# A change to a kernel

A Trainium2 kernel in raw Bass. Each change is traced through the code before it is run; then its result is given, and at the end why.

## The inputs

From the reference program:

~~~python
kernel_name = 'mk_recurrent_d1_jaxref_r4_7fabcd'
_drawn_inputs = setup_inputs
def setup_inputs(seed: int=0):
    np.random.seed(seed)
    _w = jnp.asarray
    def _L0_attn_setup():
        import jax, jax.numpy as jnp
        import numpy as np
        B, S, D = (4, 512, 256)
        SCALE = 1.0 / np.sqrt(D)
        key = jax.random.key(seed)
        k1, k2, k3 = jax.random.split(key, 3)
        x = jax.random.normal(k1, (B, S, D), dtype=jnp.float32)
        bound = 1.0 / np.sqrt(D)
        W_qk = jax.random.uniform(k2, (D, D), minval=-bound, maxval=bound, dtype=jnp.float32)
        W_v = jax.random.uniform(k3, (D, D), minval=-bound, maxval=bound, dtype=jnp.float32)
        alibi_slope = jnp.full((1,), 0.5, dtype=jnp.float32)
        return {'x': x, 'W_qk': W_qk, 'W_v': W_v, 'alibi_slope': alibi_slope}
    _L0_attn_in = _L0_attn_setup()
    def _L0_ffn_setup():
        import math
        import jax, jax.numpy as jnp
        import numpy as np
        B, S, D, F, E = (8, 512, 256, 1024, 8)
        CAPACITY_FACTOR = 1.0
        key = jax.random.key(seed)
        k1, k2, k3, k4 = jax.random.split(key, 4)
        x = jax.random.normal(k1, (B, S, D), dtype=jnp.float32)
        Wr = jax.random.normal(k2, (D, E), dtype=jnp.float32) * (1.0 / math.sqrt(D))
        W1 = jax.random.normal(k3, (E, D, F), dtype=jnp.float32) * (1.0 / math.sqrt(D))
        W2 = jax.random.normal(k4, (E, F, D), dtype=jnp.float32) * (1.0 / math.sqrt(F))
        return {'x': x, 'Wr': Wr, 'W1': W1, 'W2': W2}
    _L0_ffn_in = _L0_ffn_setup()
    _d = {'L0_attn_x': _L0_attn_in['x'], 'L0_attn_W_qk': _L0_attn_in['W_qk'], 'L0_attn_W_v': _L0_attn_in['W_v'], 'L0_attn_alibi_slope': _L0_attn_in['alibi_slope'], 'L0_ffn_Wr': _L0_ffn_in['Wr'], 'L0_ffn_W1': _L0_ffn_in['W1'], 'L0_ffn_W2': _L0_ffn_in['W2']}
    _x0 = _d['L0_attn_x']
    _d['L0_attn_x'] = jax.random.normal(jax.random.fold_in(jax.random.key(seed), 1), (2, 2048, 256), dtype=_x0.dtype)
    del _x0
    return _d
def setup_inputs(seed=0):
    import zlib
    import numpy as np
    out = dict(_drawn_inputs(seed))
    spreads = {}
    factors = {'L0_attn_W_qk': 3.262}
    for name, (base, spread) in spreads.items():
        noise = np.random.default_rng([zlib.crc32(name.encode()), seed]).standard_normal(out[name].shape)
        drawn = base * np.exp(spread * noise) if base else spread * noise
        out[name] = jnp.asarray(drawn.astype(out[name].dtype))
    for name, factor in factors.items():
        out[name] = (out[name] * factor).astype(out[name].dtype)
    return out
~~~

## The kernel

This version passes the check below. Parts that the changes do not touch are left out, as marked.

~~~python
from contextlib import ExitStack
import concourse.bass as bass
from concourse import mybir
P = 128
B, S, D = 2, 2048, 256
E, F = 8, 1024
T = B * S
CAP = T // E
KD = D // P
NT = S // P
TILES = B * NT
GT = 4
GTOK = GT * P
NG = NT // GT
GROUPS = B * NG
NF = F // P
SJ = CAP // P
ROW = D + 8
PCOL, TCOL = 0, 1
# ... lines 20 to 22 left out
PIECES = WCOLS // PIECE
# ... lines 24 to 31 left out
EPS = 1e-5
HALVED = 6
# ... lines 34 to 39 stand in the diff
SPLIT_AT = {1: (0, 1), 2: (2,), 3: (3,), 4: (4,), 5: (5,), 6: (6, 7)}
MAX_AT = {2: (0, 1), 3: (2, 3), 4: (4, 5), 5: (6, 7)}
# ... lines 42 to 47 left out
AX = mybir.AxisListType
def chunks(t):
    return t % NT // GT + 1 if 0 <= t < TILES else 0
def chunk_no(t, c):
    return sum(chunks(k) for k in range(t)) + c
def chunk_blocks(t, c):
# ... lines 54 to 61 stand in the diff
        def sem(name):
            return ctx.enter_context(nc.semaphore(name))
        ident = sb("ident", [P, P])
        before = sb("before", [P, P], F16)
# ... lines 66 to 82 left out
        value_mul = sb("value_mul", [P, 1])
        logit_mul = sb("logit_mul", [P, 1])
        empty = sb("empty", [P, ROW])
        xg = [sb(f"xg{k}", [P, GT, D]) for k in range(2)]
        so = [sb(f"so{k}", [P, GT, D]) for k in range(2)]
        xn = sb("xn", [P, GT, D])
# ... lines 89 to 101 left out
        sqv = sb("sqv", [P, GT])
        newton = sb("newton", [P, GT])
# ... lines 104 to 109 stand in the diff
        logits = sb("logits", [P, GT, E])
        lmax = sb("lmax", [P, GT])
# ... lines 112 to 128 left out
        slot_idx = [sb(f"slot_idx{k}", [P, GT], U32) for k in range(NX)]
        taken = sb("taken", [P, E])
        token = sb("token", [P, GT])
        sc = sb("sc", [P, 2, S])
        cmin = sb("cmin", [P, 2, NG])
        rmin = sb("rmin", [P, 2])
        rinv = sb("rinv", [P, 2])
# ... lines 136 to 152 left out
        enote = [sb(f"enote{k}", [P, SJ, ROW - D]) for k in range(2)]
        pk = [sb(f"pk{k}", [P, SJ]) for k in range(2)]
        get_idx = [sb(f"get_idx{k}", [P, SJ], U32) for k in range(2)]
        put_idx = [sb(f"put_idx{k}", [P, SJ], U32) for k in range(2)]
        hid_h = sb("hid_h", [P, HB, CAP], F16)
        hid_l = sb("hid_l", [P, HB, CAP], F16)
        gate = sb("gate", [P, SJ, D])
        wall = gate.rearrange("p j d -> p (j d)")[:, 0:2 * P]
        back = [[backs[:, j, :] for j in range(SJ)],
                [xg[j // 2].rearrange("p g d -> p (g d)")[:, j % 2 * 2 * D:(j % 2 + 1) * 2 * D] for j in range(SJ)]]
        warm = sb("warm", [P, 1])
        bank = [ctx.enter_context(nc.psum_tensor(f"bank{k}", [P, 512], F32)) for k in range(8)]
        sc_ps, tr_ps, pv_ps, aux = bank[0:2], bank[2:4], bank[4:6], bank[6:8]
        small_turn, small_back = bank[1][0:3, 0:P], bank[6][:, 0:3]
        x_ps = [pv_ps[h][:, :].bitcast(F16) for h in range(2)]
        w_turn, w_back = aux[0][0:2, 0:P], aux[1][:, 0:2]
        y_ps = [[bank[2 + 2 * k + j // 2][:, j % 2 * D:(j % 2 + 1) * D] for j in range(SJ)] for k in range(2)]
# ... lines 170 to 173 left out
        out_first = [sem(f"out_first{k}") for k in range(2)]
        rows_x = [sem(f"rows_x{k}") for k in range(2)]
# ... lines 176 to 181 stand in the diff
        back_in = [sem(f"back_in{j}") for j in range(SJ)]
        out_put = [sem(f"out_put{j}") for j in range(SJ)]
# ... lines 184 to 194 left out
        ready = sem("ready")
# ... lines 196 to 202 left out
        xT_front = sem("xT_front")
        xT_rear = sem("xT_rear")
        xn_hi = sem("xn_hi")
        xn_lo = sem("xn_lo")
        aux_full = sem("aux_full")
        aux_read = sem("aux_read")
        hi_made = sem("hi_made")
# ... lines 210 to 215 left out
        score_read = sem("score_read")
        least_made = sem("least_made")
        exp_made = sem("exp_made")
        turned = sem("turned")
# ... lines 220 to 222 left out
        s_made = sem("s_made")
# ... lines 224 to 229 left out
        w_scaled = sem("w_scaled")
        w_hi = sem("w_hi")
        w_lo = sem("w_lo")
        idx_made = sem("idx_made")
        h_full = sem("h_full")
        h_hi = sem("h_hi")
        h_lo = sem("h_lo")
        y_full = sem("y_full")
# ... lines 238 to 278 stand in the diff
            return [slice(j, j + 1) for j in range(GT)] if g == 0 else [slice(0, GT)]
        def parts_to(g, j):
            return j + 1 if g == 0 else GT + g
        def turned_to(g):
            return ((g - 2) // NX + 1) * GT * 16
        def apart(eng):
            eng.sem_inc(passed, 1)
        @block.sync
        def _(sp):
            sp.dma_start(wsmall[:, 0], w_qk.rearrange("(k p) n -> p k n", p=P)).then_inc(small_in, 16)
            sp.dma_start(wsmall[:, 1], w_v.rearrange("(k p) n -> p k n", p=P)).then_inc(small_in, 16)
            sp.dma_start(wsmall[:, 2, :, 0:E], w_r.rearrange("(k p) n -> p k n", p=P)).then_inc(small_in, 16)
            sp.dma_start(slope_c[:, :], slope.rearrange("(o n) -> o n", o=1).partition_broadcast(P)
                         ).then_inc(slope_in, 16)
            def spread(e):
                sp.wait_ge(w_maxed, e + 1)
                sp.dma_start(tops[e, 0:2 * P].rearrange("(p m) -> p m", m=2), wmax[:, :]).then_inc(w_put, 16)
                sp.wait_ge(w_put, e * 16 + 16)
                sp.dma_start(wall[:, :], tops[e, 0:2 * P].partition_broadcast(P)).then_inc(w_spread, 16)
            def turn(g):
                at = key_slot(g // NG, g % NG)
                if g > NG:
                    sp.wait_ge(score_full, chunk_no(NT, 0))
                for j in range(GT):
                    sp.wait_ge(xn_lo, parts_to(g, j))
                    sp.dma_start_transpose(xT[:, at, j, :, :], halves[g % NX][:, j, :]).then_inc(xT_in[g % NX], 16)
# ... lines 305 to 315 left out
            def group_s(g):
                sp.wait_ge(s_made, g * GT + GT)
                sp.dma_start(rows_g[g][:, :, D:2 * D], so[g % 2][:, :, :]).then_inc(rows_s[g % 2], 16)
            def next_rows(e):
                k = e % 2
                if e >= 2:
                    sp.wait_ge(h_full, (e - 1) * NF)
                    sp.wait_ge(idx_made, e - 1)
                sp.dma_start(enote[k][:, :, :], slots_e[e][:, :, D:ROW]).then_inc(enote_in[k], 16)
                sp.dma_start_transpose(xeT[k][:, :, :], slots_r[e]).then_inc(xeT_in[k], 16)
            def next_weights(e):
                k = e % 2
                sp.wait_ge(w_lo, (e - 1) * 2 * PIECES)
                sp.dma_start(wraw[k][:, :, :], w_k[e]).then_inc(w_in[k], 16)
            sp.wait_ge(small_in, 48)
# ... lines 331 to 366 stand in the diff
            count = [0]
            def step(ins):
                count[0] += 1
                ins.then_inc(pool_step, 1)
# ... lines 371 to 374 left out
            g_.memset(empty[:, D + TCOL:D + TCOL + 1], NOWHERE).then_inc(consts_made, 1)
# ... lines 376 to 396 left out
            def inverse(g):
# ... lines 398 to 409 left out
                g_.tensor_tensor(rstd[k][:, :], newton[:, :], rec[:, :], ALU.mult).then_inc(rstd_made, 1)
            def normed(g):
                pool.wait_ge(rstd_made, g + 1)
                pool.wait_ge(xn_lo, parts_to(g - 1, GT - 1))
                for j in range(GT):
                    last = g_.tensor_scalar(xn[:, j, :], xg[g % 2][:, j, :], mv[g % 2][:, j, 0:1],
# ... lines 416 to 422 stand in the diff
                step(g_.tensor_tensor(taken[:, :], counts[:, GT, :], taken[:, :], ALU.add))
                step(g_.tensor_tensor(placed[:, :, :], place[:, :, :], chosen[:, :, :], ALU.mult))
                settle()
                step(g_.tensor_tensor(sum4[:, :, :], placed[:, :, 0:4], placed[:, :, 4:8], ALU.add))
# ... lines 427 to 447 left out
            for g in range(GROUPS):
# ... lines 449 to 465 left out
                for j in range(GT):
                    g_.indirect_dma_start(
                        slots[:, :], bass.IndirectOffsetOnAxis(ap=slot_idx[k][:, j:j + 1], axis=0),
                        xnr[k][:, j, :], None, bounds_check=T - 1, oob_is_err=False).then_inc(slots_out[k], 16)
            def fetch(e, k, j):
                g_.indirect_dma_start(
# ... lines 472 to 480 stand in the diff
            def put(e, k, j):
                pool.wait_ge(done_made, e * SJ + j + 1 + SJ)
# ... lines 483 to 489 stand in the diff
                pool.sem_inc(put_over, 1)
            def expert(e, k):
                if e:
                    put_landed(e - 1)
                for j in range(SJ):
# ... lines 495 to 514 stand in the diff
        def _(dve):
            v = nc.vector
            count = [0]
            def step(ins):
                count[0] += 1
                ins.then_inc(dve_step, 1)
                dve.wait_ge(dve_step, count[0])
            def norm_stats(g, tiles):
                k = g % 2
                dve.wait_ge(x_in[k], (g // 2 + 1) * 16)
                for j in tiles:
                    last = v.bn_stats(stats[:, j, :], xg[k][:, j, :])
                step(last)
            def norm_var(g):
                if g >= 2:
                    dve.wait_ge(xn_made, parts_to(g - 2, GT - 1))
                for j in range(GT):
                    last = v.bn_aggr(mv[g % 2][:, j, :], stats[:, j, :])
                step(last)
                v.tensor_scalar(var[g % 2][:, :], mv[g % 2][:, :, 1], EPS, None, ALU.add).then_inc(var_made, 1)
# ... lines 535 to 587 left out
            def value_weights():
# ... lines 589 to 591 left out
                for k in range(KD):
                    dve.wait_ge(small_hi, 3 + k)
                    last = v.scalar_tensor_tensor(wvr_l[:, k, 0:D], tr_ps[k][:, 0:D], small_up[:, 1:2],
                                                  wvr_h[:, k, 0:D], ALU.mult, ALU.subtract)
                last.then_inc(values_ready, 1)
            def bias_table():
                dve.wait_ge(bias_raw, 1)
                dve.wait_ge(slope_in, 16)
                v.tensor_scalar(bias[:, :], bias[:, :], slope_c[:, 0:1], bias_mul[:, 0:1], ALU.mult, ALU.mult
                                ).then_inc(bias_made, 1)
            def unit(g, n):
# ... lines 603 to 612 stand in the diff
                elif n < RANK:
                    j = n - VAL
                    v.scalar_tensor_tensor(v_l[:, at, j, :], a[:, 0:D], ACC_DOWN, v_h[:, at, j, 0:D],
                                           ALU.mult, ALU.subtract)
                    v.tensor_scalar(logits[:, j, :], a[:, D:D + E], logit_mul[:, 0:1], None, ALU.mult
                                    ).then_inc(aux_read, 1)
# ... lines 619 to 624 left out
            def choose(g, u):
# ... lines 626 to 639 left out
                step(v.tensor_reduce(lsum[:, :], lexp[:, :, :], AX.X, ALU.add))
                v.reciprocal(note[g % NX][:, :, PCOL], lsum[:, :]).then_inc(prob_set, 1)
            def score(t, c):
# ... lines 643 to 649 stand in the diff
                if c == chunks(t) - 1:
                    dve.wait_ge(score_read, n + 1)
                    if c:
                        v.tensor_reduce(rmin[:, k:k + 1], cmin[:, k, 0:c + 1], AX.X, ALU.min
                                        ).then_inc(least_made, 1)
                    else:
                        dve.sem_inc(least_made, 1)
            def low(t, c):
# ... lines 658 to 660 left out
                v.scalar_tensor_tensor(pT_l[:, t % 2, cols], tr_ps[n % 2][:, 0:w], P_UP, pT_h[:, t % 2, cols],
                                       ALU.mult, ALU.subtract).then_inc(pT_lo, 1)
            def finish(t):
# ... lines 664 to 669 stand in the diff
                                ALU.mult, ALU.mult).then_inc(s_made, 1)
            def largest(buf, q):
                m, cols = piece(q)
                last = v.tensor_reduce(pmax[:, m, q % PIECES:q % PIECES + 1], buf[:, m, cols], AX.X, ALU.max,
# ... lines 674 to 681 left out
            def scale(e, k):
# ... lines 683 to 689 left out
                v.tensor_scalar(ymul[k][:, :], wdn[:, 0:1], wdn[:, 1:2], 1.0 / X_UP, ALU.mult, ALU.mult
                                ).then_inc(w_scaled, 1)
            def split_low(buf, e, k, q):
                m, cols = piece(q)
                dve.wait_ge(w_hi, e * 2 * PIECES + q + 1)
                v.scalar_tensor_tensor(w_l[k][:, m, cols], buf[:, m, cols], wup[k][:, m:m + 1], w_h[k][:, m, cols],
                                       ALU.mult, ALU.subtract).then_inc(w_lo, 1)
            def take_rows(e):
                k = e % 2
                dve.wait_ge(enote_in[k], e // 2 * 16 + 16)
                dve.wait_ge(w_scaled, e + 1)
# ... lines 701 to 707 stand in the diff
                v.scalar_tensor_tensor(hid_l[:, f % HB, :], sc_ps[f % 2][:, :], 0.0, hid_h[:, f % HB, :],
                                       ALU.max, ALU.subtract).then_inc(h_lo, 1)
# ... lines 710 to 717 left out
            for n in range(RANK):
# ... lines 719 to 721 left out
                if n == VAL:
                    dve.wait_ge(masked, 1)
                    score(0, 0)
                    for j in range(GT):
                        normed(1, j)
# ... lines 727 to 751 stand in the diff
                if t == FIRST_SCALE:
                    scale(0, 0)
                for q in share(FIRST_SPLIT, t):
                    split_low(raw, 0, 0, q)
# ... lines 756 to 772 stand in the diff
                            repeat_top(e + 1)
                        if f == min(SPLIT_AT):
                            scale(e + 1, o)
                        for q in SPLIT_AT.get(f, ()):
                            split_low(wraw[o], e + 1, o, q)
                    if far:
                        if f == min(MAX_AT):
                            dve.wait_ge(w_in[k], e // 2 * 16 + (48 if k else 16))
                        for q in MAX_AT.get(f, ()):
# ... lines 782 to 794 stand in the diff
            act.dma_start(xg[0][:, :, :], x_g[0]).then_inc(x_in[0], 16)
            act.dma_start(xg[1][:, :, :], x_g[1]).then_inc(x_in[1], 16)
            act.wait_ge(consts_made, 1)
            act.wait_ge(small_in, 48)
            act.dma_start(slots.rearrange("(k p) r -> p k r", p=P),
                          empty[:, :].unsqueeze(1).to_broadcast([P, T // P, ROW])).then_inc(slots_empty, 16)
            def split(g):
                k = g % NX
                if g >= NX:
                    act.wait_ge(slots_out[k], g // NX * GT * 16)
                    if g - NX < 2:
                        act.wait_ge(x_turned, (g - NX) * 2 + 2)
                    else:
                        act.wait_ge(xT_in[k], turned_to(g - NX))
                for j in parts(g):
                    act.wait_ge(xn_made, parts_to(g, j.start))
                    a_.activation(xn_h[k][:, j, :], xn[:, j, :], ACT.Copy, scale=X_UP).then_inc(xn_hi, 1)
            def unit(g, n):
                if n == RANK:
                    return
# ... lines 815 to 821 stand in the diff
                    a_.activation(qT_h[g % 2][:, n - QRY, :], a[:, :], ACT.Copy, scale=ACC_DOWN).then_inc(hi_made, 1)
                else:
                    a_.activation(v_h[:, at, n - VAL, 0:D], a[:, 0:D], ACT.Copy, scale=ACC_DOWN).then_inc(hi_made, 1)
                    if n == RANK - 1:
                        act.wait_ge(below_made, g + 1)
                        a_.activation(lexp[:, :, :], below[:, :, :], ACT.Exp).then_inc(lexp_made, 1)
            def probs(t, cs):
                k = t % 2
                act.wait_ge(least_made, t + 1)
                for c in cs:
                    cols = slice(c * GTOK, c * GTOK + chunk_blocks(t, c) * P)
                    a_.activation(sc[:, k, cols], sc[:, k, cols], ACT.Exp, bias=least(t), scale=-1.0
                                  ).then_inc(exp_made, 1)
# ... lines 835 to 857 left out
            def front(g):
                act.wait_ge(x_turned, 2 * g + 1)
                a_.activation(xT[:, g, 0:2, :, :].rearrange("p j k t -> p (j k t)"), x_ps[0][:, :], ACT.Copy
                              ).then_inc(xT_front, 1)
            split(0)
            small_highs()
            for n in range(RANK):
                unit(0, n)
                if n == VAL:
                    probs(0, range(1))
# ... lines 868 to 884 stand in the diff
            a_.activation(warm[:, :], empty[:, 0:1], ACT.Silu)
            for f in range(LEAD):
                hidden(f, f)
            def expert(e):
                k, o, more = e % 2, 1 - e % 2, e + 1 < E
                for f in range(NF):
                    if more or f + LEAD < NF:
                        hidden(e * NF + f + LEAD, f + LEAD)
# ... lines 893 to 905 stand in the diff
                pe.matmul(ps, a_h, b_h, start=first, stop=False, skip_group_check=shared)
# ... lines 907 to 927 stand in the diff
                                       xT[:, at, :, d, :], xT[:, at, :, KD + d, :], d == 0, d == KD - 1)
                elif n < RANK:
                    if u == VAL:
                        pe.wait_ge(values_ready, 1)
                    j = n - VAL
                    for d in range(KD):
                        last = product(a[:, 0:D + E], xT[:, at, j, d, :], xT[:, at, j, KD + d, :],
                                       wvr_h[:, d, :], wvr_l[:, d, :], d == 0, d == KD - 1)
                else:
# ... lines 937 to 943 left out
                    for j in range(GT):
                        last = pe.matmul(a[:, GT * E:GT * E + E], ones[:, :], chosen[:, j, :], start=False,
                                         stop=j == GT - 1, skip_group_check=True)
                last.then_inc(aux_full, 1)
            def score(t, c):
# ... lines 949 to 960 stand in the diff
                n = chunk_no(t, c)
                pe.wait_ge(exp_made, n + 1)
                if n >= 2:
                    pe.wait_ge(pT_lo, n - 1)
                for q in range(chunk_blocks(t, c)):
                    col = c * GTOK + q * P
                    last = pe.transpose(tr_ps[n % 2][:, q * P:(q + 1) * P], sc[:, t % 2, col:col + P], ident[:, :])
                last.then_inc(turned, 1)
            def values(t, c):
# ... lines 970 to 976 stand in the diff
                    kb = c * GT + q
                    rows_ = slice(kb * P, (kb + 1) * P)
                    pe.matmul(pv_ps[t % 2][:, 0:D + 1], pT_h[:, t % 2, rows_], v_h[:, at, q, 0:D + 1],
                              start=kb == 0, stop=False)
                    pe.matmul(pv_ps[t % 2][:, 0:D], pT_h[:, t % 2, rows_], v_l[:, at, q, :], start=False, stop=False)
                    last = pe.matmul(pv_ps[t % 2][:, 0:D + 1], pT_l[:, t % 2, rows_], v_h[:, at, q, 0:D + 1],
                                     start=False, stop=kb == t % NT)
                if c == chunks(t) - 1:
                    last.then_inc(pv_full, 1)
            def up(e, f, k, first=False):
# ... lines 987 to 991 left out
                for d in range(KD):
                    cols = slice(d * F + f * P, d * F + (f + 1) * P)
                    last = product(sc_ps[f % 2][:, :], w_h[k][:, 0, cols], w_l[k][:, 0, cols],
# ... lines 995 to 1012 left out
            def turn_x(g):
                for h in range(2):
                    if g:
                        pe.wait_ge(xT_rear if h else xT_front, 1)
                    for j in range(2 * h, 2 * h + 2):
                        pe.wait_ge(xn_lo, parts_to(g, j))
                        for b in range(2 * KD):
                            at = (j % 2 * 2 * KD + b) * P
                            last = pe.transpose(x_ps[h][:, at:at + P], halves[g][:, j, b * P:(b + 1) * P],
# ... lines 1022 to 1026 left out
            for k in range(KD):
                for j in range(KD):
                    last = pe.transpose(tr_ps[k][:, j * P:(j + 1) * P], wsmall[:, 1, j, k * P:(k + 1) * P], ident[:, :])
                last.then_inc(wv_turned, 1)
# ... lines 1031 to 1037 left out
            for n in range(RANK):
                unit(0, n)
# ... lines 1040 to 1061 stand in the diff
                    if f + LEAD < NF:
# ... lines 1063 to 1068 stand in the diff
                        pe.wait_ge(w_repeated, e)
                        pe.wait_ge(w_scaled, e + 1)
                        pe.transpose(w_back, wrep[:, :], ident[0:2, 0:2]).then_inc(w_told, 1)
                    if e + 2 < E and f == NF - 1:
# ... lines 1073 to 1076 left out
                if not more:
                    for j in range(0, SJ, 2):
                        for f in range(NF - LEAD, NF):
# ... lines 1080 to 1085 stand in the diff
    from concourse.bass_utils import run_bass_kernel_spmd
    def plain(name):
        return np.ascontiguousarray(np.asarray(inputs[name]))
    w1 = plain("L0_ffn_W1").reshape(E, KD, P, F).transpose(0, 2, 1, 3).reshape(E, P, WCOLS)
# ... lines 1090 to 1095 left out
    nc = bacc.Bacc("TRN2", target_bir_lowering=False, num_devices=1)
    args = [nc.dram_tensor(n, a.shape, mybir.dt.from_np(a.dtype), kind="ExternalInput").ap()
            for n, a in arrays.items()]
    args.append(nc.dram_tensor("out_0", (T, D), F32, kind="ExternalOutput").ap())
# ... lines 1100 to 1105 stand in the diff
~~~

## The check

Each version is built for the chip and then run in the instruction-level simulator with its race detector on. The run must end, and the outputs must be finite and agree with the reference within bounds. A version can fail by a data race, a semaphore race, a deadlock, NaN or inf, wrong values, a read of memory that it has not written, or a refusal by the build. The simulator fills memory that was never written with NaN and refuses most reads of bytes that still belong to an earlier tile.

## Change 1, to the kernel above

~~~diff
--- before.py
+++ after.py
@@ -34,6 +34,8 @@
 SPLIT, QRY, VAL = -1, 0, KD
 RANK = HALVED
 UNITS = HALVED + 1
+LATE = GROUPS - 1
+REST = TILES - GT
 HB = 4
 NX = 3
 LEAD = 2
@@ -54,8 +56,17 @@
     return GT if c < chunks(t) - 1 else t % GT + 1
 def key_slot(b, g):
     return g if g else b * NG
-ALL_CHUNKS = sum(chunks(t) for t in range(TILES))
-def layer_kernel(nc, x, w_qk, w_v, slope, w_r, w_e, out, slots, rows, tops):
+def coming(t):
+    return chunks(t + 1) if t + 1 != REST else 0
+def left(t):
+    return chunks(t - 1) if t != REST else 0
+def unit_no(g, n):
+    order = n if g < LATE else n - VAL if n >= VAL else GT + 1 + n - QRY
+    return g * UNITS + order
+def half_no(g, n):
+    order = n if g < LATE else n - VAL if n >= VAL else GT + n - QRY
+    return g * HALVED + order
+def layer_kernel(nc, x, w_qk, w_v, slope, w_r, w_e, out, slots, rows, tops, gates):
     with ExitStack() as ctx:
         def sb(name, shape, dt=F32):
             return ctx.enter_context(nc.sbuf_tensor(name, shape, dt))
@@ -104,6 +115,7 @@
         rstd = [sb(f"rstd{k}", [P, GT]) for k in range(2)]
         xT = sb("xT", [P, NG + 1, GT, 2 * KD, P], F16)
         v_h = sb("v_h", [P, NG + 1, GT, VCOLS], F16)
+        even = sb("even", [P, 4 * KD])
         v_l = sb("v_l", [P, NG + 1, GT, D], F16)
         qT_h = [sb(f"qT_h{k}", [P, KD, GTOK], F16) for k in range(2)]
         qT_l = [sb(f"qT_l{k}", [P, KD, GTOK], F16) for k in range(2)]
@@ -176,6 +188,10 @@
         rows_s = [sem(f"rows_s{k}") for k in range(2)]
         slots_out = [sem(f"slots_out{k}") for k in range(NX)]
         w_in = [sem("w_in_sc"), sem("w_in_raw")]
+        gates_put = sem("gates_put")
+        last_x = sem("last_x")
+        last_gates = sem("last_gates")
+        out_last = sem("out_last")
         xT_in = [sem(f"xT_in{k}") for k in range(NX)]
         xeT_in = [sem(f"xeT_in{k}") for k in range(2)]
         enote_in = [sem(f"enote_in{k}") for k in range(2)]
@@ -238,41 +254,54 @@
         gate_made = sem("gate_made")
         gated = sem("gated")
         done_made = sem("done_made")
+        zero_made = sem("zero_made")
+        last_product = sem("last_product")
+        mixed_pool = sem("mixed_pool")
+        mixed_dve = sem("mixed_dve")
         put_over = sem("put_over")
         passed = sem("passed")
         x_g = x.rearrange("(g j p) d -> g p j d", p=P, j=GT)
         out_g = out.rearrange("(g j p) d -> g p j d", p=P, j=GT)
         rows_g = rows.rearrange("(g j p) d -> g p j d", p=P, j=GT)
+        gates_e = gates.rearrange("(e j p) d -> e p j d", p=P, j=SJ)
+        last_s, last_g, last_in = so[LATE % 2], so[1 - LATE % 2], xn
         slots_e = slots.rearrange("(e j p) d -> e p j d", p=P, j=SJ)
         slots_r = slots[:, 0:D].bitcast(F16).rearrange("(e r) d -> e r d", r=CAP)
         w_k = w_e.rearrange("e k p n -> e p k n")
         block = ctx.enter_context(nc.Block())
+        def score_bank(t, n):
+            return aux[n % 2] if t == REST else sc_ps[n % 2]
         def least(t):
             return cmin[:, t % 2, 0:1] if chunks(t) == 1 else rmin[:, t % 2:t % 2 + 1]
         def steps(t):
-            return range(max(chunks(t + 1), chunks(t), chunks(t - 1)))
+            return range(max(coming(t), chunks(t), left(t)))
         def last_step(t, c):
             return c == len(steps(t)) - 1
         def units_after(t, c):
             g, j = t // GT + 1, t % GT
             first, last = c == 0, last_step(t, c)
             late = [(0, RANK)] * (t == 0 and first)
-            if g == GROUPS:
-                return late
-            if j == 0:
+            if g >= LATE:
+                mine = []
+            elif j == 0:
                 mine = [QRY, QRY + 1] * last
             else:
                 mine = [[VAL, VAL + 1], [VAL + 2, VAL + 3], [RANK]][j - 1] * first
             at, when = (1, last) if t // GT == NG else (GT - 2, last)
-            later = [(g + 1, SPLIT)] * (j == at and when and g + 1 < GROUPS)
-            return late + [(g, n) for n in mine] + later
+            later = [(g + 1, SPLIT)] * (j == at and when and g + 1 < LATE)
+            end = {REST - 7: [SPLIT] * last,
+                   REST - 5: [VAL, VAL + 1] * last,
+                   REST - 4: [VAL + 2, VAL + 3] * first + [RANK] * last,
+                   REST - 2: [QRY, QRY + 1] * last}.get(t, [])
+            return late + [(g, n) for n in mine] + later + [(LATE, n) for n in end]
         FIRST_MAX, FIRST_SCALE, FIRST_SPLIT = (8, 9, 10, 11), 12, tuple(range(12, 20))
-        SECOND_MAX = (22, 23, 24, 25, 26, 27, 28, 29)
+        SECOND_MAX = (22, 22, 23, 23, 24, 24, 25, 25, 25, 25, 26, 26, 26, 27, 27, 27)
         SECOND_LOAD = 20
-        FIRST_ROWS = TILES - 2
+        FIRST_ROWS = REST - 2
         def share(tiles, t):
             n = 2 * PIECES // len(tiles)
-            return range(tiles.index(t) * n, (tiles.index(t) + 1) * n) if t in tiles else ()
+            at = [k for k in range(len(tiles)) if tiles[k] == t]
+            return range(at[0] * n, (at[-1] + 1) * n) if at else ()
         def piece(q):
             return q // PIECES, slice(q % PIECES * PIECE, (q % PIECES + 1) * PIECE)
         def parts(g):
@@ -331,36 +360,52 @@
             group_out(0)
             group_in(0)
             sp.dma_start(raw[:, :, :], w_k[0]).then_inc(w_in[1], 16)
-            for t in range(TILES):
+            for t in range(REST):
                 g = t // GT
-                if t % GT == 0 and g + 1 < GROUPS:
+                if t % GT == 0 and g + 1 < LATE:
                     group_out(g + 1)
                 if t % GT == 1:
                     if g + 3 < GROUPS:
                         group_in(g + 1)
                     if g:
                         group_s(g - 1)
-                if t % GT == GT - 2 and g + 2 < GROUPS:
+                if t % GT == GT - 2 and g + 2 < LATE:
                     turn(g + 2)
+                if t == REST - 7:
+                    turn(LATE)
                 if t == FIRST_SCALE - 1:
                     spread(0)
                 if t == SECOND_LOAD:
                     sp.wait_ge(w_lo, 2 * PIECES)
                     sp.dma_start(raw[:, :, :], w_k[1]).then_inc(w_in[1], 16)
-                if t == FIRST_ROWS - 1:
+                if t == FIRST_ROWS:
                     for k in range(NX):
                         sp.wait_ge(slots_out[k], len(range(k, GROUPS, NX)) * GT * 16)
                     next_rows(0)
                     next_rows(1)
-                    spread(1)
-            sp.wait_ge(turned, ALL_CHUNKS)
+            spread(1)
+            sp.wait_ge(turned, chunk_no(REST, 0))
             sp.dma_start(sc[:, :, :], w_k[2]).then_inc(w_in[0], 16)
-            sp.wait_ge(s_made, TILES)
-            sp.dma_start(rows_g[GROUPS - 1][:, :, D:2 * D], so[1][:, :, :]).then_inc(rows_s[1], 16)
-            for e in range(E - 2):
+            group_s(LATE - 1)
+            def gates_out(e):
+                sp.wait_ge(gate_made, (e + 1) * SJ + 2 * SJ)
+                sp.dma_start(gates_e[e], gate[:, :, :]).then_inc(gates_put, 16)
+            for e in range(E):
+                gates_out(e)
+                if e == 0:
+                    sp.wait_ge(xn_lo, parts_to(LATE, GT - 1))
+                    sp.dma_start(last_in[:, :, :], x_g[LATE]).then_inc(last_x, 16)
                 if e + 3 < E:
                     next_weights(e + 3)
-                next_rows(e + 2)
+                if e + 2 < E:
+                    next_rows(e + 2)
+            for j in range(GT):
+                if j < 2:
+                    sp.wait_ge(mixed_pool, j + 1)
+                else:
+                    sp.wait_ge(mixed_dve, j - 1)
+                sp.dma_start(out_g[LATE][:, j, :], last_s[:, j, :]).then_inc(out_last, 16)
+            sp.wait_ge(out_last, GT * 16)
         @block.gpsimd
         def _(pool):
             g_ = nc.gpsimd
@@ -416,7 +461,7 @@
                                             rstd[g % 2][:, j:j + 1], ALU.subtract, ALU.mult)
                 last.then_inc(xn_made, 1)
             def route(g):
-                pool.wait_ge(aux_read, (g + 1) * UNITS)
+                pool.wait_ge(aux_read, unit_no(g, RANK) + 1)
                 step(g_.tensor_tensor(place[:, :, :], counts[:, 0:GT, :],
                                       taken[:, :].unsqueeze(1).to_broadcast([P, GT, E]), ALU.add))
                 settle()
@@ -472,9 +517,11 @@
                     back[k][j][:, :], None, rows[:, :],
                     bass.IndirectOffsetOnAxis(ap=get_idx[k][:, j:j + 1], axis=0)).then_inc(back_in[j], 16)
             for k in range(2):
-                pool.wait_ge(rows_s[k], GROUPS // 2 * 16)
-                pool.wait_ge(rows_x[k], GROUPS // 2 * 16)
-                pool.wait_ge(out_first[k], GROUPS // 2 * 16)
+                n = len(range(k, LATE, 2)) * 16
+                pool.wait_ge(rows_s[k], n)
+                pool.wait_ge(rows_x[k], n)
+                pool.wait_ge(out_first[k], n)
+            g_.memset(last_g[:, :, :], 0.0).then_inc(zero_made, 1)
             pool.wait_ge(idx_made, 1)
             for j in range(SJ):
                 fetch(0, 0, j)
@@ -483,7 +530,8 @@
                 apart(pool)
                 g_.indirect_dma_start(
                     out[:, :], bass.IndirectOffsetOnAxis(ap=put_idx[k][:, j:j + 1], axis=0),
-                    back[k][j][:, 0:D], None, bounds_check=T - 1, oob_is_err=False).then_inc(out_put[j], 16)
+                    back[k][j][:, 0:D], None, bounds_check=REST * P - 1, oob_is_err=False
+                    ).then_inc(out_put[j], 16)
             def put_landed(e):
                 for j in range(SJ):
                     pool.wait_ge(out_put[j], e * 16 + 16)
@@ -495,20 +543,33 @@
                     b = back[k][j]
                     pool.wait_ge(gate_made, e * SJ + j + 1 + 2 * SJ)
                     pool.wait_ge(back_in[j], e * 16 + 16)
-                    g_.tensor_tensor(gate[:, j, :], gate[:, j, :], b[:, D:2 * D], ALU.mult).then_inc(gated, 1)
+                    g_.tensor_tensor(b[:, D:2 * D], gate[:, j, :], b[:, D:2 * D], ALU.mult).then_inc(gated, 1)
                     pool.wait_ge(gated, e * SJ + j + 1)
-                    g_.tensor_tensor(b[:, 0:D], gate[:, j, :], b[:, 0:D], ALU.add).then_inc(done_made, 1)
+                    g_.tensor_tensor(b[:, 0:D], b[:, D:2 * D], b[:, 0:D], ALU.add).then_inc(done_made, 1)
                 for j in range(SJ):
                     put(e, k, j)
-                pool.wait_ge(idx_made, e + 2)
-                for j in range(SJ):
-                    pool.wait_ge(h_hi, (e + 1) * NF + LEAD + 1 + j + 1)
+                if e + 1 < E:
+                    pool.wait_ge(idx_made, e + 2)
                     apart(pool)
-                    fetch(e + 1, 1 - k, j)
-            for e in range(E - 1):
+                    for j in range(SJ):
+                        fetch(e + 1, 1 - k, j)
+            for e in range(E):
                 expert(e, e % 2)
-            for j in range(SJ):
-                put(E - 1, 1, j)
+            pool.wait_ge(zero_made, 1)
+            pool.wait_ge(gates_put, E * 16)
+            apart(pool)
+            for j in range(GT):
+                g_.indirect_dma_start(
+                    last_g[:, j, :], None, gates[:, :],
+                    bass.IndirectOffsetOnAxis(ap=slot_idx[LATE % NX][:, j:j + 1], axis=0),
+                    bounds_check=T - 1, oob_is_err=False).then_inc(last_gates, 16)
+            pool.wait_ge(last_gates, GT * 16)
+            pool.wait_ge(last_x, 16)
+            for j in range(2):
+                pool.wait_ge(s_made, REST + j + 1)
+                g_.tensor_tensor(last_s[:, j, :], last_s[:, j, :], last_g[:, j, :], ALU.mult).then_inc(last_product, 1)
+                pool.wait_ge(last_product, j + 1)
+                g_.tensor_tensor(last_s[:, j, :], last_s[:, j, :], last_in[:, j, :], ALU.add).then_inc(mixed_pool, 1)
             for j in range(SJ):
                 pool.wait_ge(out_put[j], 16 * E)
         @block.vector
@@ -603,10 +664,10 @@
                 if n == SPLIT:
                     split(g)
                     return
-                u = g * UNITS + n
+                u = unit_no(g, n)
                 a, at = aux[u % 2], key_slot(g // NG, g % NG)
                 if n < HALVED:
-                    dve.wait_ge(hi_made, g * HALVED + n + 1)
+                    dve.wait_ge(hi_made, half_no(g, n) + 1)
                 if n < VAL:
                     v.scalar_tensor_tensor(qT_l[g % 2][:, n - QRY, :], a[:, :], ACC_DOWN, qT_h[g % 2][:, n - QRY, :],
                                            ALU.mult, ALU.subtract).then_inc(aux_read, 1)
@@ -643,7 +704,7 @@
                 n, w, k = chunk_no(t, c), chunk_blocks(t, c) * P, t % 2
                 lo = S - P - t % NT * P + c * GTOK
                 dve.wait_ge(score_full, n + 1)
-                last = v.tensor_tensor_reduce(sc[:, k, c * GTOK:c * GTOK + w], sc_ps[n % 2][:, 0:w],
+                last = v.tensor_tensor_reduce(sc[:, k, c * GTOK:c * GTOK + w], score_bank(t, n)[:, 0:w],
                                               bias[:, lo:lo + w], score_mul[:, 0:1], 3e38, ALU.add, ALU.min,
                                               cmin[:, k, c:c + 1])
                 last.then_inc(score_read, 1)
@@ -664,6 +725,14 @@
                 k, g = t % 2, t // GT
                 dve.wait_ge(pv_full, t + 1)
                 step(v.reciprocal(rinv[:, k:k + 1], pv_ps[k][:, D:D + 1]))
+                if t >= REST + 2:
+                    j = t - REST
+                    v.scalar_tensor_tensor(last_s[:, j, :], pv_ps[k][:, 0:D], rinv[:, k:k + 1], last_g[:, j, :],
+                                           ALU.mult, ALU.mult).then_inc(s_made, 1)
+                    dve.wait_ge(s_made, t + 1)
+                    dve.wait_ge(last_x, 16)
+                    v.tensor_tensor(last_s[:, j, :], last_s[:, j, :], last_in[:, j, :], ALU.add).then_inc(mixed_dve, 1)
+                    return
                 if t % GT == 0 and g >= 2:
                     dve.wait_ge(rows_s[g % 2], g // 2 * 16)
                 v.tensor_scalar(so[g % 2][:, t % GT, :], pv_ps[k][:, 0:D], rinv[:, k:k + 1], value_mul[:, 0:1],
@@ -701,7 +770,7 @@
                 if e:
                     dve.wait_ge(put_over, e)
                 v.tensor_scalar(pk[k][:, :], enote[k][:, :, PCOL], ymul[k][:, 0:1], None, ALU.mult)
-                v.tensor_scalar(get_idx[k][:, :], enote[k][:, :, TCOL], float(T - 1), None, ALU.min)
+                v.tensor_scalar(get_idx[k][:, :], enote[k][:, :, TCOL], float(REST * P - 1), None, ALU.min)
                 v.tensor_copy(put_idx[k][:, :], enote[k][:, :, TCOL]).then_inc(idx_made, 1)
             def hidden(m, f):
                 dve.wait_ge(h_hi, m + 1)
@@ -727,25 +796,30 @@
                 if n == VAL + 1:
                     split(1)
             rear(1)
-            for t in range(TILES):
+            def tile(t):
                 for c in steps(t):
-                    if c < chunks(t + 1):
+                    if c < coming(t):
                         score(t + 1, c)
                     if c < chunks(t):
                         low(t, c)
-                    if c == chunks(t - 1) - 1:
+                    if c == left(t) - 1:
                         finish(t - 1)
                     for g, n in units_after(t, c):
                         unit(g, n)
+            for t in range(REST):
+                tile(t)
                 if t == 1:
                     for j in range(GT):
                         normed(2, j)
-                if t % GT == 0 and t // GT + 2 < GROUPS and t // GT != NG:
+                if t % GT == 0 and t // GT + 2 < LATE and t // GT != NG:
                     norm_stats(t // GT + 2, range(GT))
                     norm_var(t // GT + 2)
                 if t == NT - 1:
                     norm_stats(NG + 2, range(GT))
                     norm_var(NG + 2)
+                if t == REST - 2 * GT - 1:
+                    norm_stats(LATE, range(GT))
+                    norm_var(LATE)
                 for q in share(FIRST_MAX, t):
                     dve.wait_ge(w_in[1], 16)
                     largest(raw, q)
@@ -756,17 +830,17 @@
                 for q in share(SECOND_MAX, t):
                     dve.wait_ge(w_in[1], 32)
                     largest(raw, q)
-                if t == FIRST_ROWS:
-                    take_rows(0)
             hidden(0, 0)
-            finish(TILES - 1)
+            finish(REST - 1)
             hidden(1, 1)
             def expert(e):
                 k, o, more, far = e % 2, 1 - e % 2, e + 1 < E, e + 2 < E
                 for f in range(NF):
                     if more or f + LEAD < NF:
                         hidden(e * NF + f + LEAD, f + LEAD)
-                    if e and f == 2:
+                    if not more and f < chunks(REST):
+                        score(REST, f)
+                    if f == 2:
                         take_rows(e)
                     if more:
                         if f == 0 and e:
@@ -782,13 +856,12 @@
                             largest(wraw[k], q)
             for e in range(E):
                 expert(e)
-            for j in range(SJ):
-                dve.wait_ge(gate_made, (E - 1) * SJ + j + 1 + 2 * SJ)
-                dve.wait_ge(back_in[j], E * 16)
-                b = back[(E - 1) % 2][j]
-                v.tensor_tensor(gate[:, j, :], gate[:, j, :], b[:, D:2 * D], ALU.mult).then_inc(gated, 1)
-                dve.wait_ge(gated, (E - 1) * SJ + j + 1)
-                v.tensor_tensor(b[:, 0:D], gate[:, j, :], b[:, 0:D], ALU.add).then_inc(done_made, 1)
+            for t in range(REST, TILES):
+                tile(t)
+                if t == REST + 1:
+                    dve.wait_ge(last_gates, GT * 16)
+                    step(v.tensor_scalar(last_g[:, 2:GT, :], last_g[:, 2:GT, :], value_mul[:, 0:1], None, ALU.mult))
+            finish(TILES - 1)
         @block.scalar
         def _(act):
             a_ = nc.scalar
@@ -815,7 +888,7 @@
                 if n == SPLIT:
                     split(g)
                     return
-                u = g * UNITS + n
+                u = unit_no(g, n)
                 a, at = aux[u % 2], key_slot(g // NG, g % NG)
                 act.wait_ge(aux_full, u + 1)
                 if n < VAL:
@@ -868,17 +941,19 @@
                 if n == VAL + 1:
                     split(1)
             front(1)
-            for t in range(TILES):
+            def tile(t):
                 for c in steps(t):
                     if c < chunks(t):
                         high(t, c)
-                    ahead = min(chunks(t + 1), 2) if last_step(t, c) and (c or t % GT != 1) else 0
+                    ahead = min(coming(t), 2) if last_step(t, c) and (c or t % GT != 1) else 0
                     if ahead:
                         probs(t + 1, range(ahead))
                     for g, n in units_after(t, c):
                         unit(g, n)
-                if ahead < chunks(t + 1):
-                    probs(t + 1, range(ahead, chunks(t + 1)))
+                if ahead < coming(t):
+                    probs(t + 1, range(ahead, coming(t)))
+            for t in range(REST):
+                tile(t)
                 for q in share(FIRST_SPLIT, t):
                     split_high(raw, 0, 0, q)
             act.wait_ge(consts_made, 1)
@@ -893,13 +968,21 @@
                     if more:
                         for q in SPLIT_AT.get(f, ()):
                             split_high(wraw[o], e + 1, o, q)
+                if not more:
+                    probs(REST, range(chunks(REST)))
+                    a_.activation(warm[:, :], empty[:, 0:1], ACT.Silu)
                 act.wait_ge(idx_made, e + 1)
+                if e:
+                    act.wait_ge(gates_put, e * 16)
                 for j in range(SJ):
                     act.wait_ge(y_full, e * (SJ // 2) + j // 2 + 1)
                     act.wait_ge(done_made, e * SJ + SJ)
                     a_.activation(gate[:, j, :], y_ps[k][j], ACT.Silu, scale=pk[k][:, j:j + 1]).then_inc(gate_made, 1)
             for e in range(E):
                 expert(e)
+            a_.activation(warm[:, :], empty[:, 0:1], ACT.Exp)
+            for t in range(REST, TILES):
+                tile(t)
         @block.tensor
         def _(pe):
             def product(ps, a_h, a_l, b_h, b_l, first, last, shared=False):
@@ -907,21 +990,21 @@
                 pe.matmul(ps, a_h, b_l, start=False, stop=False, skip_group_check=shared)
                 return pe.matmul(ps, a_l, b_h, start=False, stop=last, skip_group_check=shared)
             def unit(g, n):
-                u = g * UNITS + n
+                u = unit_no(g, n)
                 a, at = aux[u % 2], key_slot(g // NG, g % NG)
                 if n == SPLIT:
                     return
                 if u >= 2:
                     pe.wait_ge(aux_read, u - 1)
+                if u == g * UNITS:
+                    if g < 2:
+                        pe.wait_ge(xT_front, g + 1)
+                        pe.wait_ge(xT_rear, g + 1)
+                    else:
+                        pe.wait_ge(xT_in[g % NX], turned_to(g))
+                    if g == 0:
+                        pe.wait_ge(ready, 1)
                 if n < VAL:
-                    if n == QRY:
-                        if g < 2:
-                            pe.wait_ge(xT_front, g + 1)
-                            pe.wait_ge(xT_rear, g + 1)
-                        else:
-                            pe.wait_ge(xT_in[g % NX], turned_to(g))
-                        if g == 0:
-                            pe.wait_ge(ready, 1)
                     cols = slice((n - QRY) * P, (n - QRY + 1) * P)
                     for d in range(KD):
                         last = product(a[:, :], wqk_h[:, d, cols], wqk_l[:, d, cols],
@@ -949,12 +1032,12 @@
                 n, m, w, g = chunk_no(t, c), chunk_blocks(t, c), chunk_blocks(t, c) * P, t // GT
                 at = key_slot(t // NT, c)
                 if c == 0 and t % GT == 0:
-                    pe.wait_ge(aux_read, g * UNITS + VAL)
+                    pe.wait_ge(aux_read, unit_no(g, VAL - 1) + 1)
                 if n >= 2:
                     pe.wait_ge(score_read, n - 1)
                 rows_ = slice(t % GT * P, (t % GT + 1) * P)
                 for d in range(KD):
-                    last = product(sc_ps[n % 2][:, 0:w], qT_h[g % 2][:, d, rows_], qT_l[g % 2][:, d, rows_],
+                    last = product(score_bank(t, n)[:, 0:w], qT_h[g % 2][:, d, rows_], qT_l[g % 2][:, d, rows_],
                                    xT[:, at, 0:m, d, :], xT[:, at, 0:m, KD + d, :], d == 0, d == KD - 1)
                 last.then_inc(score_full, 1)
             def turn(t, c):
@@ -970,7 +1053,7 @@
                 n, at = chunk_no(t, c), key_slot(t // NT, c)
                 pe.wait_ge(pT_lo, n + 1)
                 if c == chunks(t) - 1:
-                    pe.wait_ge(aux_read, t // GT * UNITS + VAL + t % GT + 1)
+                    pe.wait_ge(aux_read, unit_no(t // GT, VAL + t % GT) + 1)
                 if c == 0 and t >= 2:
                     pe.wait_ge(s_made, t - 1)
                 for q in range(chunk_blocks(t, c)):
@@ -1040,22 +1123,24 @@
                 if n == QRY + 1:
                     score(0, 0)
             turn_x(1)
-            for t in range(TILES):
+            def tile(t):
                 for c in steps(t):
-                    if c < chunks(t + 1):
+                    if c < coming(t):
                         score(t + 1, c)
-                    if c < chunks(t - 1):
+                    if c < left(t):
                         values(t - 1, c)
                     if c < chunks(t):
                         turn(t, c)
                     for g, n in units_after(t, c):
                         unit(g, n)
-            pe.wait_ge(score_read, ALL_CHUNKS)
+            for t in range(REST):
+                tile(t)
+            pe.wait_ge(score_read, chunk_no(REST, 0))
             up(0, 0, 0, True)
-            for c in range(chunks(TILES - 1)):
-                values(TILES - 1, c)
+            for c in range(chunks(REST - 1)):
+                values(REST - 1, c)
             up(0, 1, 0, True)
-            pe.wait_ge(s_made, TILES)
+            pe.wait_ge(s_made, REST)
             def expert(e):
                 k, o, more = e % 2, 1 - e % 2, e + 1 < E
                 for f in range(NF):
@@ -1063,6 +1148,10 @@
                         up(e, f + LEAD, k)
                     elif more:
                         up(e + 1, f + LEAD - NF, o)
+                    if not more and f < chunks(REST):
+                        if f == 0:
+                            pe.wait_ge(w_scaled, E)
+                        score(REST, f)
                     if more or f < NF - LEAD:
                         down(e, f, k)
                     if more and e and f == 1:
@@ -1080,6 +1169,13 @@
                             down(e, f, k, range(j, j + 2))
             for e in range(E):
                 expert(e)
+            pe.wait_ge(gate_made, (E - 1) * SJ + 2 * SJ)
+            for t in range(REST, TILES):
+                if t == REST + 1:
+                    pe.wait_ge(gate_made, E * SJ + 2 * SJ)
+                tile(t)
+            for c in range(chunks(TILES - 1)):
+                values(TILES - 1, c)
 def kernel(**inputs):
     import numpy as np
     import concourse.bacc as bacc
@@ -1100,6 +1196,7 @@
     args.append(nc.dram_tensor("slots", (T, ROW), F32).ap())
     args.append(nc.dram_tensor("rows", (T, 2 * D), F32).ap())
     args.append(nc.dram_tensor("tops", (E + 1, 3 * P), F32).ap())
+    args.append(nc.dram_tensor("gates", (T, D), F32).ap())
     layer_kernel(nc, *args)
     r = run_bass_kernel_spmd(nc, [arrays], core_ids=[0])
     return r.results[0]["out_0"].reshape(B, S, D)
~~~

### Trace

1. The diff, hunk by hunk.
 - Constants: `LATE` = 7, `REST` = 28.
 - `coming`, `left`, `unit_no`, `half_no`: tile counts around tile 28, and the unit order of group 7 (values, rank, queries).
 - Buffers: `even` (32 bytes a partition), DRAM `gates`; `last_s` = so[1], `last_g` = so[0], `last_in` = xn.
 - Semaphores: `gates_put`, `last_x`, `last_gates`, `out_last`, `zero_made`, `last_product`, `mixed_pool`, `mixed_dve`.
 - Schedule: `score_bank`, `units_after`, `SECOND_MAX`, `FIRST_ROWS`, `share`.
 - SP: tile loop to 28, `turn(LATE)` at t = 21, `spread(1)` after the loop, `gates_out`, final stores.
 - Pool: `route` count, fewer rows_* waits, memset of so[0], in-place gating in `back`, gather of `gates`, mixing.
 - DVE, ACT, PE: tiles 28..31 run after the experts, with `score(REST, f)` inside expert 7.

2. Unit order. For group 6, g = t // 4 + 1 = 6 over t = 20..23: queries at 20, values at 21 and 22, RANK first at 23 (number 48). For group 7: SPLIT at 21, VAL and VAL+1 last at 23 (49, 50), VAL+2 and VAL+3 first at 24 (51, 52), RANK last at 24 (53), queries at 26 (54, 55). `unit_no(7, VAL)` = 49 + 0 and `unit_no(7, QRY)` = 49 + 5 agree. `half_no` gives 42..45 for values and 46, 47 for queries, the order in which ACT makes them. `route(7)` waits for 54, reached by unit 53. The numbering closes.

3. Does group 7's xT arrive before PE needs it? `if u == g * UNITS:` with u = 49 fires at VAL and waits `turned_to(7)` = (5 // 3 + 1) * 64 = 128 on xT_in[1], used by groups 4 and 7. Slot 3 was last read by batch 0 scores, and `sp.wait_ge(score_full, chunk_no(NT, 0))` covers those. Closed.

4. The DVE statistics of group 7 come after tile 19, and the split at tile 21. qT_h[1] is rewritten at t = 26; its former user, group 5, serves tiles 20..23. No overlap there.

5. `share` and `SECOND_MAX`. The new tuple is 22 twice, 23 twice, 24 twice, 25 four times, 26 three times, 27 three times: 16 entries. `n = 2 * PIECES // len(tiles)` is therefore 2 * PIECES // 16. The old tuple had 8 entries. What is PIECES? `PIECES = WCOLS // PIECE` has its operands left out, but the printed uses fix it.

6. Every expert from 1 on is split only by `for q in SPLIT_AT.get(f, ()):`, and `SPLIT_AT` lists pieces 0, 1, 2, 3, 4, 5, 6, 7: eight. `MAX_AT` also lists 0..7. `split_low` waits `dve.wait_ge(w_hi, e * 2 * PIECES + q + 1)`. Expert 2 with q = 0 needs 4 * PIECES + 1, to which expert 1's split contributes eight pieces. Expert 0's split contributes 8 * (2 * PIECES // 8). With PIECES = 8 the counts after experts 0 and 1 would be 16 + 8 = 24, and the second matrix (m = q // PIECES = 1) of expert 1 would never be split. With PIECES = 4 all agree: 8 per expert, m = 0 for q 0..3 and m = 1 for q 4..7. So the passing code has 2 * PIECES = 8.

7. Then n = 8 // 16 = 0. At t = 22, `at` = [0, 1] and the result is `range(0 * 0, 2 * 0)`, empty. At t = 25, `at` = [6, 7, 8, 9], `range(0, 0)`. At t = 27, `at` = [13, 14, 15], `range(0, 0)`. `largest(raw, q)` for expert 1 is never issued. The other tuples are unharmed: FIRST_MAX 8 // 4 = 2 per tile, FIRST_SPLIT 8 // 8 = 1.

8. Who needs those maxima? SP runs `spread(1)` after its tile loop, and `spread` begins with `sp.wait_ge(w_maxed, e + 1)`, here 2. The increment of `w_maxed` lies among the lines left out of or after `largest`, so its exact place is unseen; expert 0's maxima account for the first count, met by `spread(0)`. Could a later pass over the pieces supply the second?

9. The next `largest` calls are in DVE's `expert(0)`, at f = 2..5, on wraw[0] = sc. Before them stands `dve.wait_ge(w_in[k], e // 2 * 16 + (48 if k else 16))`, that is w_in[0] >= 16. The only increment to w_in[0] by then is `sp.dma_start(sc[:, :, :], w_k[2]).then_inc(w_in[0], 16)`, which SP issues after `spread(1)`. So SP waits for DVE's second maximum and DVE waits for SP's load. Earlier still, at f = 1, DVE runs `scale(1, 1)`, whose waits are left out. On every schedule neither side can go on; nothing in the printed code breaks the cycle.

10. Remaining places. The pool's gating now writes `b[:, D:2 * D]`, leaving `gate` for `gates_out(e)`; ACT waits `gates_put` e * 16 before reuse. `last_g` is zeroed after rows_s[0] reaches 4 * 16 (groups 0, 2, 4, 6), the group 6 rows being sent by `group_s(LATE - 1)`. Closed.

11. PSUM for the late tiles: `score(REST, f)` uses aux banks 6 and 7 while experts use banks 0..5. `turn(28)` writes banks 2 and 3 after gate_made 36, the end of expert 6. `values` write banks 4 and 5 after gate_made 40. The PSUM page's bank rule in the Trainium skill is respected by these waits.

12. In `gates_out` before `next_weights(e + 3)`, w_k[3] is sent after expert 0's gates; its first need is DVE's maxima in expert 1 (w_in[1] >= 48). That ordering by itself makes no cycle.

13. Weighing. The late schedule, the new DRAM path and the bank use hold in the printed lines. The sixteen-entry tuple against eight pieces gives an empty share, so expert 1's weight maxima are never taken and SP's `spread(1)` waits for ever, with DVE held behind SP's load of w_k[2]. This is met at the end of the tile phase on every schedule. The one reservation is that PIECES is deduced from `SPLIT_AT`, `MAX_AT` and the waits, not read. The forecast is a hang.

Verdict before the run: it deadlocks (chance of passing: 21 in 100).

### Result

The version deadlocked.

~~~text
DeadlockException: Deadlock detected!
simulate(): machine quiescent with 61 timeline(s) still parked — deadlock:
  core 0 I-180: parked on SemWait { wait: SyncWait { sync_type: semaphore, id: 175, ant_name: Some("w_maxed"), wait_mode: sem_ge_imm, wait_value: Some(2), wait_reg: None }, receive_overhead_ns: 0 }
  core 0 I-2168: parked on SemWait { wait: SyncWait { sync_type: semaphore, id: 177, ant_name: Some("w_spread"), wait_mode: sem_ge_imm, wait_value: Some(32), wait_reg: None }, receive_overhead_ns: 7 }
  core 0 I-3127: parked on SemWait { wait: SyncWait { sync_type: semaphore, id: 181, ant_name: Some("w_scaled"), wait_mode: sem_ge_imm, wait_value: Some(2), wait_reg: None }, receive_overhead_ns: 8 }
[cut]
~~~

## Trying a fix

Steps 7 to 9 found it: the empty share leaves `w_maxed` below the 2 that I-180 awaits, so `w_spread` misses 32 (I-2168) and `w_scaled` misses 2 (I-3127). The message is then cut. The repair tried here gives `SECOND_MAX` one entry per piece, eight, within tiles 22 to 27.

~~~diff
--- before.py
+++ after.py
@@ -296,5 +296,5 @@
             return late + [(g, n) for n in mine] + later + [(LATE, n) for n in end]
         FIRST_MAX, FIRST_SCALE, FIRST_SPLIT = (8, 9, 10, 11), 12, tuple(range(12, 20))
-        SECOND_MAX = (22, 22, 23, 23, 24, 24, 25, 25, 25, 25, 26, 26, 26, 27, 27, 27)
+        SECOND_MAX = (22, 23, 24, 25, 25, 26, 27, 27)
         SECOND_LOAD = 20
         FIRST_ROWS = REST - 2
~~~

With eight entries `n` is 1, and the new `share` yields pieces 0 to 7 once each in ascending order, tiles 25 and 27 taking two. All come before DVE leaves `range(REST)`, so `spread(1)` can pass without `w_k[2]`. No buffer or count is added. The risk is a second fault in the late schedule, the `gates` path or the reuse of `sc` and `so`, none of which the stopped run reached. Chance of passing: 69 in 100.

The patched version failed with a data race.

~~~text
RaceCondition: Single-core race (core 0)
WRITE(warm) without proper synchronization with prior op WRITE(warm) which is Activation instruction #366, but this WRITE is only synchronized with Activation instructions through #361.
Prior Instruction I-3478 : ACT Activation out=[dt.float32@warm_set:[[1, 128], [1, 1]]] in=[dt.float32@empty_set:[[264, 128], [1, 1]], 0, 1, 0] func=ActivationFunctionType.Silu 
Current Instruction I-3493 : ACT Activation out=[dt.float32@warm_set:[[1, 128], [1, 1]]] in=[dt.float32@empty_set:[[264, 128], [1, 1]], 0, 1, 0] func=ActivationFunctionType.Exp 
~~~

### A second try, on top of the first

The run shows the first fault gone: ACT now reaches its `Exp` after expert 7, exposing another one that the deadlock hid. The change adds two writes of `warm`: `Silu` in expert 7 (I-3478, #366) and `Exp` after the experts (I-3493). `Silu` has no `then_inc`. Before it, `probs(REST, ...)` issues four activations, since `chunks(28)` is 4; those are likely #362 to #365. The waits between the two writes, on `idx_made`, `gates_put`, `y_full` and `done_made`, rest on earlier work, so the ordering ends at #361. Program order alone is not accepted. The added `Exp` line sets the race off. A repair can be a wait or an explicit drain that covers `Silu`, or separate bytes. Neither result is used, and the change's `even` has no other use, so `Exp` can write there.

~~~diff
--- before.py
+++ after.py
@@ -981,5 +981,5 @@
             for e in range(E):
                 expert(e)
-            a_.activation(warm[:, :], empty[:, 0:1], ACT.Exp)
+            a_.activation(even[:, 0:1], empty[:, 0:1], ACT.Exp)
             for t in range(REST, TILES):
                 tile(t)
~~~

`even` is allocated by the change and named nowhere else, so this write meets no earlier access and needs no new wait, and the space total stays the same. `Exp` is still issued before tiles 28 to 31. The remaining risk is those tiles themselves: the score and value banks, the gather from `gates` and the mixing into `last_s` have not yet been run to the end. Their printed waits appear to cover them. Chance of passing: 73 in 100.

The patched version passed the check.

The last run confirms that the first try's eight-entry tuple and the write to `even` pass together. The tuple alone failed with the race; the write to `even` was not run without the tuple, and the patched version was not run on a chip. Separate bytes cure the race, though no printed line reads `warm`, and the late schedule and the early `Exp` are kept. The first forecast's "none of which the stopped run reached" is too wide: group 7's units come at tiles 23 to 26, before DVE's likely park in `scale(1, 1)`.

## Why change 1 failed

The rule for the deadlock comes from the code: a wait whose increment is never issued cannot end. The earlier `SECOND_MAX` had eight entries against 2 * PIECES = 8, so the same division gave one piece per entry and all the maxima were taken.

The rule for the race comes from the detector's message: two activations that write the same bytes need a wait that rests on the first one's completion, or an explicit drain between them, even though both are on one engine. Before the change the printed lines wrote `warm` once, ahead of the experts, so that wait had nothing to cover.

A chip would hang on the first fault too (not run); the Trainium skill's page on debugging hangs names unsatisfiable semaphore waits as a cause. What a chip would do with the two writes of `warm` was not run; no printed line reads either result.

The trace in hindsight. The forecast was right, and by the real cause of the deadlock. Steps 6 and 7 decided it. Step 9's "DVE waits for SP's load" and step 13's "held behind SP's load of w_k[2]" are likely false: `scale(1, 1)` at f = 1 comes before the `w_in` wait at f = 2, and the message shows a park on `w_spread` at 32. Step 11's "experts use banks 0..5" is false: the experts' transpose into `w_back` is in `aux[1]`, bank 7; `pe.wait_ge(w_scaled, E)` precedes the late scores.

No step looked at the two activations that the change adds on `warm`, so the trace missed the race that the deadlock hid. PIECES was deduced, and steps 8 and 9 leaned on left-out lines of `largest` and `scale`. The first result settles the doubt about a later source of the second `w_maxed` count. The patched version passed with steps 2 and 3's group 7 order unchanged.

To carry over. When a schedule tuple's length feeds an integer division that hands out work, recompute the quotient for the new length, and check that the ranges still cover every piece some semaphore count depends on. Check throwaway activations that write a shared scratch tensor as well: each needs its own bytes, or a wait or an explicit drain that covers the write before it.
